# A change to a kernel

A Trainium2 kernel in raw Bass. Each change is traced through the code before it is run; then its result is given, and at the end why.

## The inputs

From the reference program:

~~~python
kernel_name = 'mk_decoder_postln_d1_seqx_r8_e54a5b'
~~~

The reference program's inputs, by name, type and shape:

~~~text
x: float32 [128, 64, 128]
ctx_1024: float32 [128, 64, 128]
L0_attn_W_in: float32 [512, 128]
L0_attn_conv_w: float32 [256, 4]
L0_attn_conv_b: float32 [256]
L0_attn_W_xp: float32 [40, 256]
L0_attn_W_dt: float32 [256, 8]
L0_attn_b_dt: float32 [256]
L0_attn_A_log: float32 [256, 16]
L0_attn_D: float32 [256]
L0_attn_W_out: float32 [128, 256]
L0_xattn_wq_w: float32 [128, 128]
L0_xattn_wq_b: float32 [128]
L0_xattn_wk_w: float32 [128, 128]
L0_xattn_wk_b: float32 [128]
L0_xattn_wv_w: float32 [128, 128]
L0_xattn_wv_b: float32 [128]
L0_xattn_wo_w: float32 [128, 128]
L0_xattn_wo_b: float32 [128]
L0_ffn_router_w: float32 [8, 128]
L0_ffn_fc1_w: float32 [8, 512, 128]
L0_ffn_fc1_b: float32 [8, 512]
L0_ffn_fc2_w: float32 [8, 128, 512]
L0_ffn_fc2_b: float32 [8, 128]
~~~

## The kernel

This version passes the check below. Parts that the changes do not touch are left out, as marked.

~~~python
from contextlib import ExitStack
import concourse.bass as bass
from concourse import mybir
BATCH, SEQ, D = 128, 64, 128
E_IN, NSTATE, NCONV, DTR = 256, 16, 4, 8
HEADS, DH = 16, 8
NEXP, HID = 8, 512
P = 128
TOK = 512
CHUNKS = BATCH * SEQ // TOK
NB = TOK // SEQ
NT = TOK // P
HALVES = E_IN // P
HB4 = HID // P
SLOTS = NSTATE
EPS = 1e-5
START = {"F": 0, "S": 1, "A": 2, "M": 3, "O": 4}
COLS = {}
_n = 0
for _name, _w in [("conv_w", HALVES * NCONV), ("conv_b", HALVES), ("b_dt", HALVES), ("skip_d", HALVES),
                  ("a_log", HALVES * NSTATE), ("bq", 1), ("bk", 1), ("bv", 1), ("b1", NEXP * HB4),
                  ("router", NEXP), ("group_mask", 4), ("head_mask", 4), ("half_mask", 2),
                  ("ident", P), ("w_dt_rows", E_IN), ("select", 32),
                  ("tie_order", NEXP), ("w_xp", HALVES * 104), ("w_in", 2 * E_IN), ("w_out", HALVES * D),
                  ("wq", D), ("wk", D), ("wv", D), ("wo", D)]:
# ... lines 26 to 32 left out
HIDDEN_SLOTS = {0: 0, 1: 4, 4: 8, 5: 12, 8: 16, 9: 20, 12: 24, 13: 28}
PROJECT_SLOTS = {2: 0, 3: 1, 6: 2, 7: 3, 10: 4, 11: 5, 14: 6, 15: 7}
UNITS = NSTATE * HALVES
ADDS = UNITS - HALVES
DECAY_RING, SCAN_RING = 8, 4
# ... lines 38 to 44 stand in the diff
NF = 5
def decoder_layer(nc, x_t, x_tok, ctx_t, params, w1, w2, out):
    F32, F32R, BF16 = mybir.dt.float32, mybir.dt.float32r, mybir.dt.bfloat16
    ALU, ACT, AX = mybir.AluOpType, mybir.ActivationFunctionType, mybir.AxisListType
    ctx = ExitStack()
    with ctx:
# ... lines 51 to 54 left out
        def sem(name):
            return ctx.enter_context(nc.semaphore(name))
# ... lines 57 to 60 left out
        select_bf = sb("select_bf", [96, 32], BF16)
# ... lines 62 to 66 left out
        xt = sb("xt", [P, 2, TOK])
        dt = sb("dt", [P, 2, HALVES, TOK])
        du = sb("du", [P, 2, HALVES, TOK])
        xc = sb("xc", [P, 2, HALVES, TOK])
        bc3 = sb("bc3", [96, 2, TOK], BF16)
        low = sb("low", [P, TOK])
        dt_low, comb_t = low[96:96 + DTR, :], low[0:NEXP, :]
        gz = sb("gz", [P, HALVES, TOK])
        decay = sb("decay", [P, DECAY_RING, TOK])
        state = sb("state", [P, SCAN_RING, TOK])
        c_all = sb("c_all", [P, 2, TOK])
        prod = sb("prod", [P, HALVES, TOK])
        ysum = sb("ysum", [P, 2, HALVES, TOK])
        xtok = sb("xtok", [P, NT, D])
        ctxs = sb("ctxs", [P, TOK])
        x1 = sb("x1", [P, NT, D])
        x1t = sb("x1t", [P, TOK])
# ... lines 84 to 88 left out
        att = sb("att", [P, NT, D])
        mx = sb("mx", [P, 2, 8])
        rden = sb("rden", [P, HEADS])
        x2 = sb("x2", [P, NT, D])
# ... lines 93 to 101 left out
        acc = sb("acc", [P, NT, D])
        obuf = att
        rl = sb("rl", [P, 4, NT, NEXP])
        rm = sb("rm", [P, 6, NT])
        comb = sb("comb", [P, NT, NEXP])
        ones_row = x2t[0:1, 0:P]
        def pc(name, a=0, b=None, rows=P, row0=0):
            lo, hi = COLS[name]
            return par[row0:row0 + rows, lo + a:(hi if b is None else lo + b)]
        ident = pc("ident")
        b_ps, c_ps, f_ps, y_ps = pb("b_ps"), pb("c_ps"), pb("f_ps"), pb("y_ps")
# ... lines 113 to 115 left out
        xt_in, ctx_in, xtok_in, stored = sem("xt_in"), sem("ctx_in"), sem("xtok_in"), sem("stored")
        setup = {n: sem("setup_" + n) for n in ("dve", "act", "pe", "pool")}
        xproj_done = sem("f_ps_filled")
        x_in_done = sem("x_in_copied")
        conv_done = sem("conv_step")
        silu_done = sem("silu_done")
        dtlow_done = sem("dt_low_copied")
        split_done = sem("bc_split_step")
        sp_parts = sem("softplus_parts")
        sp_exp = sem("softplus_exp")
        sp_ln = sem("softplus_ln")
        dt_done = sem("dt_done")
        du_done = sem("du_done")
        b_ready = sem("b_ready")
# ... lines 130 to 136 stand in the diff
        prod_done = sem("prod_done")
        add_done = sem("product_added")
        gate_step = sem("gate_step")
        a_filled = sem("a_ps_filled")
        k_done, v_done, x1t_done = sem("k_done"), sem("v_done"), sem("x1t_done")
# ... lines 142 to 148 left out
        att_done = sem("att_done")
        att_t_done = sem("att_t_done")
        ln_step = [sem(f"ln{i + 1}_step") for i in range(3)]
        ln_rstd = [sem(f"ln{i + 1}_rstd") for i in range(3)]
        ln_out = [sem(f"ln{i + 1}_out") for i in range(3)]
        x1_biased = sem("x1_biased")
# ... lines 155 to 158 left out
        y_filled = sem("y_ps_filled")
        route_step = sem("route_step")
        route_exp = sem("route_exp")
        combt_done = sem("comb_t_done")
        acc_done = sem("acc_done")
        def at(chunk, per, k):
            v = chunk * per + k
            return max(v, 0) if isinstance(v, int) else v
        acc_order = ["e0", "e1", "b2"] + [f"e{e}" for e in range(2, NEXP)]
        LN_STEPS = [NT + 8, NT + 8, NT + 7]
# ... lines 169 to 181 left out
        def a_reader(name):
            return A_READ[a_before(name)][0]
        def a_read(c, name):
            _, per, k = A_READ[a_before(name)]
            return at(c, per, k if A_ORDER.index(name) >= 2 else k - per)
        def a_count(c, name):
            return at(c, NA, A_ORDER.index(name) + 1)
        def a_bank(name):
            return a_ps[A_ORDER.index(name) % 2]
# ... lines 191 to 196 left out
        def y_count(c, name):
            return at(c, NY, Y_ORDER.index(name) + 1)
# ... lines 199 to 246 left out
        def _(pe):
# ... lines 248 to 253 left out
            def hidden(c, units):
                for u in units:
                    pe.wait_ge(gelu_done, at(c, HID_UNITS, u - 1))
                    w_hi, w_lo = w1_hi[:, u * P:(u + 1) * P], w1_lo[:, u * P:(u + 1) * P]
                    pe.matmul(h_ps[u % 2][:], w_hi, x2t_hi[:], start=True, stop=False)
                    pe.matmul(h_ps[u % 2][:], w_lo, x2t_hi[:], start=False, stop=False)
                    if u == 0:
                        pe.wait_ge(x2t_lo_done, at(c, 1, 1))
                    pe.matmul(h_ps[u % 2][:], w_hi, x2t_lo[:], start=False, stop=True).then_inc(h_ready, 1)
            def project(c, e):
                name = f"e{e}"
                pe.wait_ge(y_reader(name), y_read(c, name))
                pe.wait_ge(gelu_done, at(c, HID_UNITS, HB4 * (e + 1)))
                for t in range(NT):
                    for j in range(HB4):
                        u = HB4 * e + j
                        mm = pe.matmul(y_ps[:, t * P:(t + 1) * P], hid[:, u % HID_RING, t * P:(t + 1) * P],
                                       w2s[:, u * D:(u + 1) * D], start=j == 0, stop=j == HB4 - 1)
                mm.then_inc(y_filled, 1)
# ... lines 273 to 286 left out
            def probs_transposed(c, t):
                pe.wait_ge(exp_done, at(c, NT, t + 1))
                for u in range(2):
                    name = f"pt{t}{u}"
                    pe.wait_ge(a_reader(name), a_read(c, name))
                    for k in range(4):
                        hp = 4 * u + k
                        mm = pe.transpose(a_bank(name)[:, k * P:(k + 1) * P],
                                          probs[:, t % 2, hp * P:(hp + 1) * P], ident)
                    mm.then_inc(a_filled, 1)
            def values(c, t):
# ... lines 298 to 302 left out
                for hp in range(8):
                    for s in range(2):
                        mm = pe.matmul(f_ps[s * SEQ:(s + 1) * SEQ, hp * 18:(hp + 1) * 18],
# ... lines 306 to 308 left out
            def q_proj(c, half):
                name = f"q{half}"
                pe.wait_ge(a_reader(name), a_read(c, name))
                if half == 0:
                    pe.wait_ge(x1t_done, at(c, 1, 1))
                pe.matmul(a_bank(name)[:, 0:256], pc("wq"), x1t[:, half * 256:(half + 1) * 256],
                          start=True, stop=True).then_inc(a_filled, 1)
            def v_proj(c, v):
                name = f"v{v}"
                pe.wait_ge(a_reader(name), a_read(c, name))
                for k in range(4):
                    b = 4 * v + k
                    for r in range(2):
                        mm = pe.matmul(a_bank(name)[r * SEQ:(r + 1) * SEQ, k * P:(k + 1) * P],
                                       ctxs[:, b * SEQ:(b + 1) * SEQ], pc("wv"), start=True, stop=True)
                mm.then_inc(a_filled, 1)
            def dt_proj(F, h):
                if h == 0:
                    pe.wait_ge(split_done, at(F, 5, 2))
                    pe.wait_ge(dtlow_done, at(F, 1, 1))
                else:
# ... lines 330 to 350 stand in the diff
                            for h in range(HALVES):
                                if h == 0:
                                    pe.wait_ge(sp_parts, at(F, 4, 0))
                                    pe.wait_ge(att_done, at(F - 2, 4, 0))
                                else:
                                    pe.wait_ge(x_in_done, at(F, 2, 1))
                                pe.matmul(f_ps[:], pc("w_in", h * P, (h + 1) * P), xt[:, p, :],
# ... lines 358 to 371 stand in the diff
                            pe.wait_ge(a_reader("k"), a_read(A, "k"))
                            pe.matmul(a_bank("k")[:], pc("wk"), ctxs[:], start=True, stop=True)\
# ... lines 374 to 405 stand in the diff
                            for t in range(NT):
                                pe.wait_ge(ln_out[1], at(M, 4, t + 1))
                                mm = pe.transpose(y_ps[:, t * P:(t + 1) * P], x2[:, t, :], ident)
                            mm.then_inc(y_filled, 1)
                            pe.wait_ge(x2t_done, at(M, 1, 1))
                            pe.wait_ge(x2t_hi_done, at(M, 1, 1))
                            for t in range(NT):
                                mm = pe.matmul(y_ps[:, t * NEXP:(t + 1) * NEXP], x2t[:, t * P:(t + 1) * P],
                                               pc("router"), start=True, stop=True)
                            mm.then_inc(y_filled, 1)
                        if s == 5:
                            pe.wait_ge(y_reader("comb"), y_read(M, "comb"))
                            pe.wait_ge(route_step, at(M, 19, 19))
                            for t in range(NT):
                                mm = pe.transpose(y_ps[0:NEXP, t * P:(t + 1) * P], comb[:, t, :], ident)
                            mm.then_inc(y_filled, 1)
                        if s == 6:
                            pe.wait_ge(y_reader("b2"), y_read(M, "b2"))
                            pe.wait_ge(combt_done, at(M, 1, 1))
                            for t in range(NT):
# ... lines 426 to 435 stand in the diff
                            pe.wait_ge(gate_step, at(A, 4, 4))
                            for t in range(NT):
                                for h in range(HALVES):
                                    mm = pe.matmul(a_bank("out")[:, t * P:(t + 1) * P],
# ... lines 440 to 483 stand in the diff
        @block.scalar
        def _(act):
            act.wait_ge(par_in, 16)
            act.activation(neg_a[:], pc("a_log"), ACT.Exp).then_inc(setup["act"], 1)
            act.wait_ge(setup["pe"], 1)
            act.activation(bo[:], f_ps[:, 0:D], ACT.Copy).then_inc(setup["act"], 1)
# ... lines 490 to 492 left out
            def decays(S, p, n):
                for h in range(HALVES):
                    u = 2 * n + h
                    act.wait_ge(scan_done, at(S, UNITS, u - DECAY_RING + 1))
                    if u == 0:
                        act.wait_ge(dt_done, at(S, 2, 2))
                    act.activation(per_seq(decay[:, u % DECAY_RING, :])[:, :, 1:],
# ... lines 500 to 516 left out
            def exp_probs(A, t):
                act.wait_ge(shift_done, at(A, 8, 2 * t + 2))
                act.activation(probs[:, t % 2, :], probs[:, t % 2, :], ACT.Exp).then_inc(exp_done, 1)
            def pt_copies(A, t):
                for u in range(2):
                    name = f"pt{t}{u}"
                    act.wait_ge(a_filled, a_count(A, name))
                    act.activation(probs_t[:, 4 * u:4 * u + 4, :], a_bank(name)[:].rearrange("p (k q) -> p k q", k=4),
                                   ACT.Copy).then_inc(pt_done, 1)
            def v_parts(A, v):
                act.wait_ge(a_filled, a_count(A, f"v{v}"))
                src = a_bank(f"v{v}")[:].rearrange("p (b k r d) -> p (b k) r d", b=4, k=8, r=2)
                dst = vv[:, 32 * v:32 * v + 32, :].rearrange("p k (r d) -> p k r d", r=2)
                for r in range(2):
                    act.activation(dst[:, :, r, 0:DH], src[:, :, r, :], ACT.Copy,
                                   scale=pc("half_mask", r, r + 1)).then_inc(v_done, 1)
            def softplus_parts(F, p, h):
                act.wait_ge(xproj_done, at(F, NF, 4 + h))
                if h == 0:
                    act.wait_ge(split_done, at(F, 5, 5))
                act.activation(dt[:, p, h, :], f_ps[:], ACT.Relu, bias=pc("b_dt", h, h + 1)).then_inc(sp_parts, 1)
                act.activation(du[:, p, h, :], f_ps[:], ACT.Abs, bias=pc("b_dt", h, h + 1)).then_inc(sp_parts, 1)
            def iteration(it, p):
                c = chunks_of(it)
                F, S, A, M = (c.get(x) for x in "FSAM")
                for s in range(SLOTS):
                    if S is not None:
                        act.wait_ge(c_ready, at(S, NSTATE, s + 1))
                        act.wait_ge(prod_done, at(S, UNITS, 2 * s - 2))
                        act.activation(c_all[:, s % 2, :], c_ps[:], ACT.Copy).then_inc(c_taken, 1)
                    if M is not None and s == 2:
                        act.wait_ge(route_step, at(M, 19, 13))
                        act.activation(rm[:, 3, :], rm[:, 2, :], ACT.Exp).then_inc(route_exp, 1)
# ... lines 550 to 574 stand in the diff
                        if s == 1:
                            act.wait_ge(a_filled, a_count(A, "k"))
                            for j in range(4):
                                act.activation(km[:, j, :], a_bank("k")[:], ACT.Identity,
                                               scale=pc("head_mask", j, j + 1), bias=kbias[:, j:j + 1])\
                                    .then_inc(k_done, 1)
                        if s == 3:
# ... lines 582 to 602 stand in the diff
                            act.wait_ge(a_filled, a_count(A, "att"))
                            act.activation(x1t[:], a_bank("att")[:], ACT.Copy).then_inc(att_t_done, 1)
                    if F is not None:
                        if s == 5:
# ... lines 607 to 614 stand in the diff
                                act.activation(du[:, p, h, :], du[:, p, h, :], ACT.Exp, scale=-1.0)\
                                    .then_inc(sp_exp, 1)
                        if s == 11:
                            for h in range(HALVES):
                                act.wait_ge(sp_exp, at(F, 2, h + 1))
                                act.activation(du[:, p, h, :], du[:, p, h, :], ACT.Ln, bias=1.0).then_inc(sp_ln, 1)
# ... lines 621 to 631 stand in the diff
            dve.memset(decay[:], 0.0).then_inc(setup["dve"], 1)
            dve.memset(ones_row, 1.0).then_inc(setup["dve"], 1)
            dve.memset(vv[:], 0.0).then_inc(setup["dve"], 1)
            dve.wait_ge(par_in, 16)
            dve.tensor_copy(select_bf[:], pc("select", rows=96)).then_inc(setup["dve"], 1)
            dve.tensor_scalar(kbias[:], pc("head_mask"), pc("bk"), None, ALU.mult).then_inc(setup["dve"], 1)
            dve.wait_ge(setup["dve"], 3)
            for r in range(2):
                one = vv[:, :, r * (DH + 1) + DH]
                dve.tensor_scalar(one, one, pc("half_mask", r, r + 1), None,
                                  ALU.add).then_inc(setup["dve"], 1)
            qv = qscale[:].rearrange("p (g k) -> p g k", k=2)
            dve.tensor_scalar(qv[:, :, 0], pc("group_mask"), float(DH) ** -0.5, None, ALU.mult)\
                .then_inc(setup["dve"], 1)
            dve.tensor_scalar(qv[:, :, 1], pc("group_mask"), pc("bq"), float(DH) ** -0.5, ALU.mult, ALU.mult)\
# ... lines 647 to 654 left out
            def ln_stats(c, i, src, made, made_at):
# ... lines 656 to 671 left out
            def ln_scale(c, i, dst, src):
                dve.wait_ge(ln_rstd[i], at(c, 1, 1))
                for t in range(NT):
                    dve.tensor_scalar(dst[:, t, :], src[:, t, :], ln_mean[:, i, t:t + 1], ln_rs[:, i, t:t + 1],
                                      ALU.subtract, ALU.mult).then_inc(ln_out[i], 1)
# ... lines 677 to 690 left out
            def shift(A, t):
                for u in range(2):
                    name = f"sc{t}{u}"
                    v = a_bank(name)[:].rearrange("p (h k) -> p h k", h=8)
                    dve.wait_ge(a_filled, a_count(A, name))
                    dve.tensor_reduce(mx[:, u, :], v, AX.X, ALU.max).then_inc(max_done, 1)
                    dve.wait_ge(max_done, at(A, 8, 2 * t + u + 1))
                    dve.tensor_tensor(probs[:, t % 2, u * TOK:(u + 1) * TOK].rearrange("p (h k) -> p h k", h=8), v,
                                      mx[:, u, :].unsqueeze(2).to_broadcast([P, 8, SEQ]), ALU.subtract)\
                        .then_inc(shift_done, 1)
            def normalise(A, t):
                v = f_ps[:, 0:HEADS * (DH + 1)].rearrange("p (h d) -> p h d", h=HEADS)
                dve.wait_ge(pv_filled, at(A, 4, t + 1))
                dve.reciprocal(rden[:], v[:, :, DH]).then_inc(rden_done, 1)
                dve.wait_ge(rden_done, at(A, 4, t + 1))
                dve.tensor_tensor(att[:, t, :].rearrange("p (h d) -> p h d", h=HEADS), v[:, :, 0:DH],
                                  rden[:].unsqueeze(2).to_broadcast([P, HEADS, DH]), ALU.mult).then_inc(att_done, 1)
# ... lines 708 to 728 left out
            def weigh_experts(M):
                dve.wait_ge(route_exp, at(M, 1, 1))
                route(M, 14, dve.tensor_scalar, rm[:, 4, :], rm[:, 3, :], 1.0, None, ALU.add)
                route(M, 15, dve.reciprocal, rm[:, 4, :], rm[:, 4, :])
                route(M, 16, dve.tensor_tensor, rm[:, 5, :], rm[:, 3, :], rm[:, 4, :], ALU.mult)
                route(M, 17, dve.tensor_tensor, rl[:, 1], rl[:, 1], over_experts(4), ALU.mult)
                route(M, 18, dve.tensor_tensor, rl[:, 2], rl[:, 2], over_experts(5), ALU.mult)
                route(M, 19, dve.tensor_tensor, comb[:], rl[:, 1], rl[:, 2], ALU.add)
# ... lines 737 to 747 left out
            def split_bc(F, p):
# ... lines 749 to 755 left out
                dve.wait_ge(split_done, at(F, 5, 2))
                dve.tensor_copy(bc3[32:64, p, :], r1[32:64]).then_inc(split_done, 1)
                dve.tensor_copy(t2[64:96], r1[64:96]).then_inc(split_done, 1)
                dve.wait_ge(split_done, at(F, 5, 4))
                dve.tensor_tensor(bc3[64:96, p, :], r1[64:96], t2[64:96], ALU.subtract).then_inc(split_done, 1)
            def iteration(it, p):
                c = chunks_of(it)
                F, S, A, M, O = (c.get(x) for x in "FSAMO")
                for s in range(SLOTS):
                    if S is not None:
                        for h in range(HALVES):
                            u = 2 * s + h
                            if h == 0:
                                if s == 0:
                                    dve.wait_ge(du_done, at(S, 2, 2))
                                dve.wait_ge(b_ready, at(S, NSTATE, s + 1))
# ... lines 772 to 806 stand in the diff
                            dve.tensor_copy(comb_t, y_ps[0:NEXP, :]).then_inc(combt_done, 1)
                        if s == 6:
                            dve.wait_ge(y_filled, y_count(M, "b2"))
                            dve.wait_ge(acc_done, at(M, 9, 2))
                            dve.tensor_tensor(acc[:], y_ps[:].rearrange("p (t d) -> p t d", t=NT), acc[:], ALU.add)\
                                .then_inc(acc_done, 1)
                    if S is not None:
                        for h in range(HALVES):
                            u = 2 * s + h
                            dve.wait_ge(decay_done, at(S, UNITS, u + 1))
                            dve.wait_ge(input_done, at(S, UNITS, u + 1))
# ... lines 818 to 823 stand in the diff
                            dve.wait_ge(add_done, at(A, ADDS, ADDS - 1 + h))
                            dve.scalar_tensor_tensor(y, xc[:, p, h, :], pc("skip_d", h, h + 1), y,
# ... lines 826 to 832 stand in the diff
                        if s == 1:
                            choose_experts(M)
                        if s == 2:
                            weigh_experts(M)
# ... lines 837 to 845 stand in the diff
                            conv_taps(F, p, [(0, 3), (1, 2)])
# ... lines 847 to 859 stand in the diff
                            dve.tensor_tensor(dt[:, p, h, :], dt[:, p, h, :], du[:, p, h, :], ALU.add)\
                                .then_inc(dt_done, 1)
                        for h in range(HALVES):
                            dve.wait_ge(dt_done, at(F, 2, h + 1))
                            dve.tensor_tensor(du[:, p, h, :], dt[:, p, h, :], xc[:, p, h, :], ALU.mult)\
# ... lines 865 to 867 left out
        def _(pool):
# ... lines 869 to 871 left out
            def rstd(c, i):
                pool.wait_ge(ln_step[i], at(c, LN_STEPS[i], LN_STEPS[i]))
                pool.tensor_tensor(ln_rs[:, i, :], ln_ve[:, i, :], half_pow[:], ALU.pow).then_inc(ln_rstd[i], 1)
            def iteration(it, p):
# ... lines 876 to 887 stand in the diff
                            if s == 0:
                                pool.wait_ge(gate_step, at(S - 1, 4, 0))
                            else:
                                pool.wait_ge(add_done, at(S, ADDS, u - 3))
                            if h == 0:
                                pool.wait_ge(c_taken, at(S, NSTATE, s + 1))
                            pool.wait_ge(scan_done, at(S, UNITS, u + 1))
# ... lines 895 to 900 stand in the diff
                                pool.wait_ge(prod_done, at(S, UNITS, 2 * s + h + 1))
                                pool.tensor_tensor(y, y, prod[:, h, :], ALU.add).then_inc(add_done, 1)
                    if M is not None and s == 0:
                        pool.wait_ge(x2t_hi_done, at(M, 1, 1))
# ... lines 905 to 907 left out
                    if A is not None and s == 4:
                        pool.wait_ge(a_filled, a_count(A, "x1t"))
                        pool.tensor_tensor(x1[:], x1[:], bo[:].unsqueeze(1).to_broadcast([P, NT, D]),
                                           ALU.add).then_inc(x1_biased, 1)
            run(pool, iteration)
def kernel(**inputs):
# ... lines 914 to 920 left out
    def put(name, m, row0=0):
        lo = COLS[name][0]
# ... lines 923 to 969 left out
~~~

## The check

Each version is built for the chip and then run in the instruction-level simulator with its race detector on. The run must end, and the outputs must be finite and agree with the reference within bounds. A version can fail by a data race, a semaphore race, a deadlock, NaN or inf, wrong values, a read of memory that it has not written, or a refusal by the build. The simulator fills memory that was never written with NaN and refuses most reads of bytes that still belong to an earlier tile. The race detector takes semaphore waits and drains, with what follows from them, as order. Queue order serves between TensorE's matmuls and transposes, except in the row-tile case below; on another engine it does not order a compute instruction's write after an earlier compute instruction's read, whatever the distance. It also counts as data races, when nothing orders them, two engines on one PSUM bank and 32-partition quadrant, reads included; two matmuls from different row tiles of one tiling mode into one bank and quadrant; and two Pool instructions in which different Q7 cores both read or both write the same 16 partitions, the cores being counted from each operand's start partition. A wait on an engine's compute instruction covers its earlier compute instructions. Most reads of SBUF or PSUM bytes last written under another tensor's name are refused, padding included.

## Change 1, to the kernel above

~~~diff
--- before.py
+++ after.py
@@ -38,7 +38,7 @@
 HID_UNITS = NEXP * HB4
 HID_RING = 8
 A_ORDER = ["k", "out", "v0", "x1t", "q0", "v1", "sc00", "sc01", "sc10", "sc11", "q1", "pt00", "pt01",
-           "pt10", "pt11", "sc20", "sc21", "sc30", "sc31", "pt20", "pt21", "pt30", "pt31", "att", "o"]
+           "sc20", "sc21", "pt10", "pt11", "sc30", "sc31", "pt20", "pt21", "pt30", "pt31", "att", "o"]
 NA = len(A_ORDER)
 Y_ORDER = ["x2t", "router", "e0", "e1", "comb", "b2", "e2", "e3", "e4", "e5", "e6", "e7"]
 NY = len(Y_ORDER)
@@ -130,7 +130,7 @@
         c_ready = sem("c_ps_filled")
         c_taken = sem("c_ps_taken")
         z_filled = sem("z_filled")
-        z_done = sem("z_gate_done")
+        z_step = sem("z_step")
         decay_done = sem("decay_done")
         input_done = sem("scan_input_done")
         scan_done = sem("scan_done")
@@ -330,21 +330,19 @@
                     pe.wait_ge(sp_parts, at(F, 4, 2))
                 pe.matmul(f_ps[:], pc("w_dt_rows", h * P, (h + 1) * P, DTR, 96),
                           dt_low, start=True, stop=True).then_inc(xproj_done, 1)
+            def broadcast(S, q, n):
+                if n == 0:
+                    pe.wait_ge(split_done, at(S, 5, 5))
+                pe.wait_ge(input_done, at(S, UNITS, 2 * n))
+                pe.matmul(b_ps[:], select_bf[:, n:n + 1].to_broadcast([96, P]), bc3[:, q, :],
+                          start=True, stop=True).then_inc(b_ready, 1)
+                pe.wait_ge(c_taken, at(S, NSTATE, n))
+                pe.matmul(c_ps[:], select_bf[:, NSTATE + n:NSTATE + n + 1].to_broadcast([96, P]),
+                          bc3[:, q, :], start=True, stop=True).then_inc(c_ready, 1)
             def iteration(it, p):
                 c = chunks_of(it)
                 F, S, A, M = (c.get(x) for x in "FSAM")
                 for s in range(SLOTS):
-                    if S is not None:
-                        if s == 0:
-                            pe.wait_ge(split_done, at(S, 5, 5))
-                        pe.wait_ge(input_done, at(S, UNITS, 2 * s))
-                        pe.matmul(b_ps[:], select_bf[:, s:s + 1].to_broadcast([96, P]), bc3[:, 1 - p, :],
-                                  start=True, stop=True).then_inc(b_ready, 1)
-                        pe.wait_ge(c_taken, at(S, NSTATE, s))
-                        if s == 6:
-                            pe.wait_ge(z_done, at(S, 2, 2))
-                        pe.matmul(c_ps[:], select_bf[:, NSTATE + s:NSTATE + s + 1].to_broadcast([96, P]),
-                                  bc3[:, 1 - p, :], start=True, stop=True).then_inc(c_ready, 1)
                     if F is not None:
                         if s == 0:
                             pe.wait_ge(xt_in, at(F, 16, 16))
@@ -358,14 +356,12 @@
                                           start=True, stop=True).then_inc(xproj_done, 1)
                         if s == 6:
                             if S is not None:
-                                pe.wait_ge(z_done, at(S, 2, 1))
+                                pe.wait_ge(z_step, at(S, 3, 3))
                             for h in range(HALVES):
                                 pe.wait_ge(silu_done, at(F, 2, h + 1))
                                 mm = pe.matmul(f_ps[0:104, :], pc("w_xp", h * 104, (h + 1) * 104),
                                                xc[:, p, h, :], start=h == 0, stop=h == 1)
                             mm.then_inc(xproj_done, 1)
-                        if s == 8:
-                            dt_proj(F, 1)
                     if A is not None:
                         if s == 0:
                             pe.wait_ge(ctx_in, at(A, 16, 16))
@@ -374,32 +370,30 @@
                                 .then_inc(a_filled, 1)
                         if s == 2:
                             v_proj(A, 0)
-                        if s == 3:
-                            pe.wait_ge(a_reader("x1t"), a_read(A, "x1t"))
-                            for t in range(NT):
-                                pe.wait_ge(ln_out[0], at(A, 4, t + 1))
-                                mm = pe.transpose(a_bank("x1t")[:, t * P:(t + 1) * P], x1[:, t, :], ident)
-                            mm.then_inc(a_filled, 1)
-                        if s == 7:
-                            q_proj(A, 1)
-                            probs_transposed(A, 0)
-                        if s == 9:
-                            scores(A, 2)
-                        if s == 10:
-                            scores(A, 3)
+                        if s == 5:
+                            scores(A, 0)
+                        if s == 6:
+                            scores(A, 1)
                         if s == 11:
                             probs_transposed(A, 2)
                         if s == 12:
                             values(A, 2)
-                            probs_transposed(A, 3)
-                        if s == 13:
-                            values(A, 3)
-                        if s == 14:
-                            pe.wait_ge(a_reader("att"), a_read(A, "att"))
-                            pe.wait_ge(att_done, at(A, 4, 4))
+                        if s == 15:
+                            pe.wait_ge(a_reader("o"), a_read(A, "o"))
+                            pe.wait_ge(att_t_done, at(A, 1, 1))
                             for t in range(NT):
-                                mm = pe.transpose(a_bank("att")[:, t * P:(t + 1) * P], att[:, t, :], ident)
+                                mm = pe.matmul(a_bank("o")[:, t * P:(t + 1) * P], x1t[:, t * P:(t + 1) * P],
+                                               pc("wo"), start=True, stop=True)
                             mm.then_inc(a_filled, 1)
+                    if M is not None:
+                        if s in (1, 4, 8, 9, 12, 13):
+                            hidden(M, range(HIDDEN_SLOTS[s], HIDDEN_SLOTS[s] + 4))
+                        if s in (3, 7, 10, 14, 15):
+                            project(M, PROJECT_SLOTS[s])
+                    if S is not None and s < SLOTS - 1:
+                        broadcast(S, 1 - p, s + 1)
+                    if F is not None and s == SLOTS - 1:
+                        broadcast(F, p, 0)
                     if M is not None:
                         if s == 0:
                             pe.wait_ge(y_reader("x2t"), y_read(M, "x2t"))
@@ -426,10 +420,10 @@
                                 mm = pe.matmul(y_ps[:, t * P:(t + 1) * P], comb_t[:, t * P:(t + 1) * P],
                                                pc("b2_rows", rows=NEXP), start=True, stop=True)
                             mm.then_inc(y_filled, 1)
-                        if s in HIDDEN_SLOTS:
+                        if s in (0, 5):
                             hidden(M, range(HIDDEN_SLOTS[s], HIDDEN_SLOTS[s] + 4))
-                    if F is not None and s == 7:
-                        dt_proj(F, 0)
+                        if s in (2, 6, 11):
+                            project(M, PROJECT_SLOTS[s])
                     if A is not None:
                         if s == 1:
                             pe.wait_ge(a_reader("out"), a_read(A, "out"))
@@ -440,44 +434,58 @@
                                                    gz[:, h, t * P:(t + 1) * P],
                                                    pc("w_out", h * D, (h + 1) * D), start=h == 0, stop=h == 1)
                             mm.then_inc(a_filled, 1)
+                        if s == 3:
+                            pe.wait_ge(a_reader("x1t"), a_read(A, "x1t"))
+                            for t in range(NT):
+                                pe.wait_ge(ln_out[0], at(A, 4, t + 1))
+                                mm = pe.transpose(a_bank("x1t")[:, t * P:(t + 1) * P], x1[:, t, :], ident)
+                            mm.then_inc(a_filled, 1)
                         if s == 4:
                             q_proj(A, 0)
                             v_proj(A, 1)
-                        if s == 5:
-                            scores(A, 0)
-                        if s == 6:
-                            scores(A, 1)
+                        if s == 7:
+                            q_proj(A, 1)
+                    if F is not None and s == 7:
+                        dt_proj(F, 0)
+                    if A is not None:
+                        if s == 7:
+                            probs_transposed(A, 0)
                         if s == 8:
+                            scores(A, 2)
+                        if s == 9:
                             if F is not None:
                                 pe.wait_ge(sp_parts, at(F, 4, 4))
                             if F is None and S is not None:
-                                pe.wait_ge(z_done, at(S, 2, 1))
+                                pe.wait_ge(z_step, at(S, 3, 3))
                             if F is None and S is None:
                                 pe.wait_ge(att_done, at(A, 4, 0))
                             values(A, 0)
                             probs_transposed(A, 1)
-                        if s == 9:
+                        if s == 10:
                             values(A, 1)
-                    if S is not None and s == 4:
-                        if F is not None:
+                            scores(A, 3)
+                        if s == 12:
+                            probs_transposed(A, 3)
+                        if s == 13:
+                            values(A, 3)
+                        if s == 14:
+                            pe.wait_ge(a_reader("att"), a_read(A, "att"))
+                            pe.wait_ge(att_done, at(A, 4, 4))
+                            for t in range(NT):
+                                mm = pe.transpose(a_bank("att")[:, t * P:(t + 1) * P], att[:, t, :], ident)
+                            mm.then_inc(a_filled, 1)
+                    if S is not None and s in (2, 4):
+                        if s == 4:
+                            pe.wait_ge(z_step, at(S, 3, 1))
+                        if s == 2 and F is not None:
                             pe.wait_ge(x_in_done, at(F, 2, 2))
-                        else:
+                        if s == 2 and F is None:
                             pe.wait_ge(att_done, at(S - 1, 4, 0))
-                        pe.matmul(f_ps[:], pc("w_in", E_IN, E_IN + P), xt[:, 1 - p, :],
+                        lo = E_IN + (s // 2 - 1) * P
+                        pe.matmul(f_ps[:], pc("w_in", lo, lo + P), xt[:, 1 - p, :],
                                   start=True, stop=True).then_inc(z_filled, 1)
-                    if S is not None and s == 5:
-                        pe.wait_ge(c_taken, at(S, NSTATE, 6))
-                        pe.matmul(c_ps[:], pc("w_in", E_IN + P, E_IN + 2 * P), xt[:, 1 - p, :],
-                                  start=True, stop=True).then_inc(z_filled, 1)
-                    if M is not None and s in PROJECT_SLOTS:
-                        project(M, PROJECT_SLOTS[s])
-                    if A is not None and s == 14:
-                        pe.wait_ge(a_reader("o"), a_read(A, "o"))
-                        pe.wait_ge(att_t_done, at(A, 1, 1))
-                        for t in range(NT):
-                            mm = pe.matmul(a_bank("o")[:, t * P:(t + 1) * P], x1t[:, t * P:(t + 1) * P],
-                                           pc("wo"), start=True, stop=True)
-                        mm.then_inc(a_filled, 1)
+                    if F is not None and s == 8:
+                        dt_proj(F, 1)
             pe.wait_ge(setup["dve"], SETUP_DVE)
             pe.wait_ge(w2_in, 16)
             run(pe, iteration)
@@ -550,25 +558,37 @@
                     if S is not None:
                         for n in DECAY_SLOTS.get(s, []):
                             decays(S, 1 - p, n)
-                    if F is not None and s == 0:
-                        for h in range(HALVES):
-                            act.wait_ge(xproj_done, at(F, NF, h + 1))
-                            if h == 0:
-                                act.wait_ge(input_done, at(F - 1, UNITS, 0))
-                            act.activation(du[:, p, h, :], f_ps[:], ACT.Copy).then_inc(x_in_done, 1)
-                    if F is not None and s == 6:
-                        act.wait_ge(xproj_done, at(F, NF, 3))
-                        act.activation(dt_low, f_ps[96:96 + DTR, :], ACT.Copy).then_inc(dtlow_done, 1)
-                    if F is not None and s == 8:
-                        softplus_parts(F, p, 1)
+                        if s == 3:
+                            act.wait_ge(z_filled, at(S, 2, 1))
+                            act.wait_ge(a_filled, a_count(S - 1, "out"))
+                            act.activation(gz[:, 0, :], f_ps[:], ACT.Copy).then_inc(z_step, 1)
+                    if F is not None:
+                        if s == 0:
+                            for h in range(HALVES):
+                                act.wait_ge(xproj_done, at(F, NF, h + 1))
+                                if h == 0:
+                                    act.wait_ge(input_done, at(F - 1, UNITS, 0))
+                                act.activation(du[:, p, h, :], f_ps[:], ACT.Copy).then_inc(x_in_done, 1)
+                        if s == 6:
+                            act.wait_ge(xproj_done, at(F, NF, 3))
+                            act.activation(dt_low, f_ps[96:96 + DTR, :], ACT.Copy).then_inc(dtlow_done, 1)
+                        if s in (8, 9):
+                            softplus_parts(F, p, s - 8)
                     if M is not None and s == 0:
                         act.wait_ge(y_filled, y_count(M, "x2t"))
                         act.wait_ge(h_ready, at(M, HID_UNITS, 0))
                         act.activation(x2t_hi[:], y_ps[:], ACT.Copy).then_inc(x2t_hi_done, 1)
                         act.activation(x2t[:], y_ps[:], ACT.Copy).then_inc(x2t_done, 1)
-                    if A is not None and s == 4:
-                        act.wait_ge(a_filled, a_count(A, "x1t"))
-                        act.activation(x1t[:], a_bank("x1t")[:], ACT.Copy).then_inc(x1t_done, 1)
+                    if A is not None:
+                        if s == 4:
+                            act.wait_ge(a_filled, a_count(A, "x1t"))
+                            act.activation(x1t[:], a_bank("x1t")[:], ACT.Copy).then_inc(x1t_done, 1)
+                        if s == 5:
+                            v_parts(A, 1)
+                        if s == 8:
+                            pt_copies(A, 0)
+                        if s == 10:
+                            pt_copies(A, 1)
                     if M is not None and s in HIDDEN_SLOTS:
                         gelus(M, range(HIDDEN_SLOTS[s], HIDDEN_SLOTS[s] + 4))
                     if A is not None:
@@ -582,21 +602,16 @@
                             v_parts(A, 0)
                         if s == 4:
                             q_parts(A, 0)
-                        if s == 5:
-                            v_parts(A, 1)
                         if s == 6:
                             exp_probs(A, 0)
                         if s == 7:
+                            exp_probs(A, 1)
                             q_parts(A, 1)
-                            pt_copies(A, 0)
-                            exp_probs(A, 1)
-                        if s == 8:
-                            pt_copies(A, 1)
                         if s == 10:
                             exp_probs(A, 2)
                         if s == 11:
+                            pt_copies(A, 2)
                             exp_probs(A, 3)
-                            pt_copies(A, 2)
                         if s == 12:
                             pt_copies(A, 3)
                         if s == 14:
@@ -607,8 +622,6 @@
                             for h in range(HALVES):
                                 act.wait_ge(conv_done, at(F, 8, 7 + h))
                                 act.activation(xc[:, p, h, :], xc[:, p, h, :], ACT.Silu).then_inc(silu_done, 1)
-                        if s == 7:
-                            softplus_parts(F, p, 0)
                         if s == 10:
                             for h in range(HALVES):
                                 act.wait_ge(sp_parts, at(F, 4, 2 * h + 2))
@@ -621,11 +634,10 @@
                         for n in FIRST_DECAYS.get(s, []):
                             decays(F, p, n)
                     if S is not None and s == 5:
-                        for h in range(HALVES):
-                            act.wait_ge(z_filled, at(S, 2, h + 1))
-                            if h == 0:
-                                act.wait_ge(a_filled, a_count(S - 1, "out"))
-                            act.activation(gz[:, h, :], (c_ps if h else f_ps)[:], ACT.Silu).then_inc(z_done, 1)
+                        act.wait_ge(z_step, at(S, 3, 1))
+                        act.activation(gz[:, 0, :], gz[:, 0, :], ACT.Silu).then_inc(z_step, 1)
+                        act.wait_ge(z_filled, at(S, 2, 2))
+                        act.activation(gz[:, 1, :], f_ps[:], ACT.Silu).then_inc(z_step, 1)
             run(act, iteration)
         @block.vector
         def _(dve):
@@ -772,35 +784,29 @@
                             dve.wait_ge(prod_done, at(S, UNITS, u - SCAN_RING + 1))
                             dve.tensor_tensor(state[:, u % SCAN_RING, :], b_ps[:], du[:, 1 - p, h, :], ALU.mult)\
                                 .then_inc(input_done, 1)
-                    if O is not None and s == 0:
-                        combine(O, NEXP - 1)
+                    if O is not None:
+                        if s == 0:
+                            combine(O, NEXP - 1)
+                        if s == 3:
+                            dve.wait_ge(stored, at(O, 16, 0))
+                            ln_scale(O, 2, obuf, acc)
+                    if M is not None and s and s - 1 in PROJECT_SLOTS:
+                        combine(M, PROJECT_SLOTS[s - 1])
                     if M is not None and s == 0:
                         ln_scale(M, 1, x2, x2)
                     if A is not None:
-                        if s == 2:
-                            dve.wait_ge(a_filled, a_count(A, "out"))
-                            dve.wait_ge(xtok_in, at(A, 16, 16))
-                            dve.tensor_tensor(x1[:], a_bank("out")[:].rearrange("p (t d) -> p t d", t=NT), xtok[:],
-                                              ALU.add).then_inc(ln_step[0], 1)
-                            ln_stats(A, 0, x1, ln_step[0], at(A, LN_STEPS[0], 1))
                         if s == 3:
                             ln_scale(A, 0, x1, x1)
-                        if s == 9:
+                        if s in (7, 9, 11):
+                            shift(A, (s - 5) // 2)
+                        if s == 10:
                             if O is not None:
                                 dve.wait_ge(stored, at(O, 16, 16))
                             normalise(A, 0)
-                        if s == 10:
+                        if s == 11:
                             normalise(A, 1)
-                        if s == 12:
-                            normalise(A, 2)
-                        if s == 15:
-                            dve.wait_ge(a_filled, a_count(A, "o"))
-                            dve.wait_ge(x1_biased, at(A, 1, 1))
-                            dve.tensor_tensor(x2[:], a_bank("o")[:].rearrange("p (t d) -> p t d", t=NT), x1[:],
-                                              ALU.add).then_inc(ln_step[1], 1)
-                            ln_stats(A, 1, x2, ln_step[1], at(A, LN_STEPS[1], 1))
-                    if F is not None and s == 7:
-                        split_bc(F, p)
+                        if s == 14:
+                            normalise(A, 3)
                     if M is not None:
                         if s == 5:
                             dve.wait_ge(y_filled, y_count(M, "comb"))
@@ -818,6 +824,8 @@
                             dve.tensor_tensor_scan(state[:, u % SCAN_RING, :], decay[:, u % DECAY_RING, :],
                                                    state[:, u % SCAN_RING, :], 0.0, ALU.mult, ALU.add)\
                                 .then_inc(scan_done, 1)
+                    if F is not None and s == 7:
+                        split_bc(F, p)
                     if A is not None and s == 0:
                         for h in range(HALVES):
                             y = ysum[:, p, h, :]
@@ -826,7 +834,7 @@
                                                      ALU.mult, ALU.add).then_inc(gate_step, 1)
                         for h in range(HALVES):
                             dve.wait_ge(gate_step, at(A, 4, h + 1))
-                            dve.wait_ge(z_done, at(A, 2, h + 1))
+                            dve.wait_ge(z_step, at(A, 3, h + 2))
                             dve.tensor_tensor(gz[:, h, :], ysum[:, p, h, :], gz[:, h, :], ALU.mult)\
                                 .then_inc(gate_step, 1)
                     if M is not None:
@@ -837,9 +845,6 @@
                     if O is not None:
                         if s == 1:
                             ln_stats(O, 2, acc, acc_done, at(O, 9, 9))
-                        if s == 3:
-                            dve.wait_ge(stored, at(O, 16, 0))
-                            ln_scale(O, 2, obuf, acc)
                     if F is not None:
                         if s == 4:
                             dve.wait_ge(gate_step, at(F - 2, 4, 4))
@@ -847,13 +852,22 @@
                         if s == 5:
                             conv_taps(F, p, [(2, 1), (3, 0)])
                     if A is not None:
-                        for t, slot in enumerate((6, 7, 9, 10)):
-                            if s == slot:
-                                shift(A, t)
-                        if s == 13:
-                            normalise(A, 3)
-                    if M is not None and s - 1 in PROJECT_SLOTS:
-                        combine(M, PROJECT_SLOTS[s - 1])
+                        if s == 2:
+                            dve.wait_ge(a_filled, a_count(A, "out"))
+                            dve.wait_ge(xtok_in, at(A, 16, 16))
+                            dve.tensor_tensor(x1[:], a_bank("out")[:].rearrange("p (t d) -> p t d", t=NT), xtok[:],
+                                              ALU.add).then_inc(ln_step[0], 1)
+                            ln_stats(A, 0, x1, ln_step[0], at(A, LN_STEPS[0], 1))
+                        if s == 6:
+                            shift(A, 0)
+                        if s == 12:
+                            normalise(A, 2)
+                        if s == 15:
+                            dve.wait_ge(a_filled, a_count(A, "o"))
+                            dve.wait_ge(x1_biased, at(A, 1, 1))
+                            dve.tensor_tensor(x2[:], a_bank("o")[:].rearrange("p (t d) -> p t d", t=NT), x1[:],
+                                              ALU.add).then_inc(ln_step[1], 1)
+                            ln_stats(A, 1, x2, ln_step[1], at(A, LN_STEPS[1], 1))
                     if F is not None and s == 12:
                         for h in range(HALVES):
                             dve.wait_ge(sp_ln, at(F, 2, h + 1))
@@ -876,12 +890,6 @@
                 c = chunks_of(it)
                 S, A, M, O = (c.get(x) for x in "SAMO")
                 for s in range(SLOTS):
-                    if O is not None and s == 2:
-                        rstd(O, 2)
-                    if A is not None and s == 2:
-                        rstd(A, 0)
-                    if A is not None and s == 15:
-                        rstd(A, 1)
                     if S is not None:
                         for h in range(HALVES):
                             u = 2 * s + h
@@ -895,6 +903,13 @@
                             pool.tensor_tensor(prod[:, h, :] if s else ysum[:, 1 - p, h, :],
                                                state[:, u % SCAN_RING, :], c_all[:, s % 2, :], ALU.mult)\
                                 .then_inc(prod_done, 1)
+                    if O is not None and s == 2:
+                        rstd(O, 2)
+                    if A is not None and s == 2:
+                        rstd(A, 0)
+                    if A is not None and s == 15:
+                        rstd(A, 1)
+                    if S is not None:
                         for h in range(HALVES):
                             y = ysum[:, 1 - p, h, :]
                             if s:
~~~

### Trace

1. Hunks, in order.
 - `A_ORDER`: sc20/sc21 move ahead of pt10/pt11 (a_ps banks, `a_filled` counts).
 - `z_done` (2 per chunk) becomes `z_step` (3 per chunk).
 - PE: new helper `broadcast` issues b_ps/c_ps one slot ahead. z gate on c_ps removed. x-projection waits `z_step` 3. dt_proj(1) goes to the slot end.
 - PE: scores 0 and 1, pt2, values 2 and "o" go ahead of the M work. hidden/project are split into early and late groups. Other A work is re-slotted. Both z matmuls use f_ps at s = 2 and 4.
 - ACT: copy of z0 to gz at s 3. softplus at 8 and 9. x1t, v1, pt0, pt1 copies go ahead of the gelus. Silu of gz at s 5.
 - DVE: combine, O scale, some shifts and normalises go ahead of the scans. x1 sum, shift 0, normalise 2 and x2 sum go after them. split_bc goes after the scans.
 - Pool: rstd goes after the products.

2. Does PE fill a_ps in the new `A_ORDER`? By slot: k(0), out(1), v0(2), x1t(3), q0 v1(4), sc0(5), sc1(6), q1 pt0(7), sc2(8), pt1(9), sc3(10), pt2(11), pt3(12), att(14), o(15). It matches the list, so counts and bank parity agree.

3. Broadcasts: n = s+1 at slots 0 to 14, n = 0 of chunk F at slot 15. With F = 0, `input_done` ≥ 0. With F = 1, it waits for 32, which is the last input of chunk 0, made by DVE at s 15. `bc3[:, p]` is read as `1 - p` in the next iteration, the same half. b_ps is freed by `input_done` 2n and c_ps by `c_taken` n. c_ps no longer carries z. Closed by those two waits.

4. f_ps sequence with all chunks present: x-in at 0, z0 at 2 after `x_in_done` 2, z1 at 4 after `z_step` 3S+1 (the ACT copy at s 3), x-projection at 6 after `z_step` 3S+3, dt_proj(0), dt_proj(1) after `sp_parts` 2, values(0) at 9 after `sp_parts` 4. Each writer waits for the previous reader. With F absent, z0 waits `att_done` 4(S-1), every normalise of earlier iterations.

5. gz: the copy at s 3 waits for `a_count(S - 1, "out")`, so the PE reads of gz are over. The in-place Silu waits `z_step` 1. The gate waits for 3A+2 and 3A+3, matching Silu h 0 and h 1. The counts agree.

6. probs[t%2] and probs_t. shift(2) overwrites probs[0], which pt0 reads. It waits for sc20, issued on PE after pt01, and a wait covers earlier PE instructions. shift(3) waits for sc30, after pt11. pt_copies(1) waits for pt10, after values(0). mx reuse: sc10 reuses sc00's bank, so its fill follows that shift. sc20 follows pt00, which had to wait for sc11's shift. These are ordered.

7. Cross-engine order at s 5 with A and M present. PE: scores(0), broadcast(6), comb, hidden 12..15. sc01 takes v1's bank and needs v_parts(1), now early in ACT s 5. That sits after the decays, whose slot table is left out, so nothing is concluded there. DVE s 5 waits for comb after its inputs, which satisfy broadcast(6) first. No cycle shows in the printed lines.

8. At s 6 the new PE order is: x-projection, `scores(A, 1)`, broadcast(7), then in the M block `y_reader("b2")`, `combt_done`, the b2 matmuls, `mm.then_inc(y_filled, 1)`, then project(2). Question: what does scores(1) need? sc10 is index 8 and shares bank 0 with sc00 at index 6. The body of `scores` is left out, but every printed a_ps filler has the wait `pe.wait_ge(a_reader(name), a_read(c, name))` ahead of its matmuls or transposes. The reader of sc00 is `shift(A, 0)`, which increments `shift_done`. For A = 1 that means `shift_done` ≥ 9, and chunk 0 leaves 8.

9. Where does DVE issue shift(A, 0)? Only under `if s == 6: shift(A, 0)` in the late A block, since the early `s in (7, 9, 11)` gives t = 1, 2, 3. Earlier in the same slot, before the scans, stands `if s == 6: dve.wait_ge(y_filled, y_count(M, "b2"))`. For M = 0 the count is 6 (x2t, router, e0, e1, comb, b2). After comb, PE has posted 5, and the sixth is b2 itself, which stands on PE behind scores(1).

10. The cycle, at iteration 3 (F 3, S 2, A 1, M 0): PE in scores(1) waits for DVE's shift of sc00. DVE is in order and sits at the b2 wait. b2 is behind scores(1) in the PE queue. Could another increment release either wait? `shift_done` rises only in shift, and `y_filled` only on PE. Neither can move. Before the change scores(1) stood in the late A block, after b2, so DVE could pass b2 and reach shift(0). Iteration 2 has no M, so it escapes.

11. Remaining slots. At s 7 shift(1) is early and needs sc10/sc11 from PE s 6. At s 9 pt1 needs shift(2), early on DVE with sc20 from PE s 8. At s 11 pt2 needs shift(3), early with sc30 from s 10. At s 12 normalise(2) is late, with values(2) early. At s 15 "o" waits for the att copy of ACT s 14. These close. Only shift(0) was left late while its dependent moved early.

12. Pool: rstd(A, 0) now follows the s 2 products and waits for DVE's late s 2 statistics. DVE s 3 then waits for rstd. No loop.

13. Weighing: no race or wrong value turned up in the printed lines ahead of iteration 3. The s 6 cycle does not depend on timing. If the unseen `scores` lacked the bank wait, sc10 would race with the shift, but the printed bank protocol makes that unlikely. The forecast is a hang at iteration 3, slot 6.

Verdict before the run: it deadlocks (chance of passing: 3 in 100).

### Result

The version deadlocked.

~~~text
DeadlockException: Deadlock detected!
simulate(): machine quiescent with 42 timeline(s) still parked — deadlock:
  core 0 I-10246: parked on SemWait { wait: SyncWait { sync_type: semaphore, id: 129, ant_name: Some("scan_done"), wait_mode: sem_ge_imm, wait_value: Some(77), wait_reg: None }, receive_overhead_ns: 35 }
  core 0 I-11302: parked on SemWait { wait: SyncWait { sync_type: semaphore, id: 125, ant_name: Some("z_filled"), wait_mode: sem_ge_reg, wait_value: None, wait_reg: Some("SP_tmp_83") }, receive_overhead_ns: 0 }
  core 0 I-4800: parked on SemWait { wait: SyncWait { sync_type: semaphore, id: 139, ant_name: Some("shift_done"), wait_mode: sem_ge_imm, wait_value: Some(10), wait_reg: None }, receive_overhead_ns: 8 }
  core 0 I-7266: parked on SemWait { wait: SyncWait { sync_type: semaphore, id: 161, ant_name: Some("y_ps_filled"), wait_mode: sem_ge_imm, wait_value: Some(6), wait_reg: None }, receive_overhead_ns: 11 }
  core 0 I-828: parked on SemWait { wait: SyncWait { sync_type: semaphore, id: 139, ant_name: Some("shift_done"), wait_mode: sem_ge_imm, wait_value: Some(9), wait_reg: None }, receive_overhead_ns: 29 }
[cut]
~~~

## Trying a fix

Steps 8 to 10 found this fault. Likely owners: `shift_done` 9 is PE in `scores(A, 1)`, 10 is ACT in `exp_probs(A, 0)`, `y_ps_filled` 6 is DVE before b2, and `scan_done` 77 is Pool at u = 12. `shift(A, 0)` must precede DVE's b2 wait.

~~~diff
--- before.py
+++ after.py
@@ -798,5 +798,5 @@
                         if s == 3:
                             ln_scale(A, 0, x1, x1)
-                        if s in (7, 9, 11):
+                        if s in (6, 7, 9, 11):
                             shift(A, (s - 5) // 2)
                         if s == 10:
@@ -859,6 +859,4 @@
                                               ALU.add).then_inc(ln_step[0], 1)
                             ln_stats(A, 0, x1, ln_step[0], at(A, LN_STEPS[0], 1))
-                        if s == 6:
-                            shift(A, 0)
                         if s == 12:
                             normalise(A, 2)
~~~

At s = 6, `(s - 5) // 2` is 0, so DVE runs shift 0 before waiting for b2. Its scores come from PE slot 5; PE already parked beyond them, so they are filled. Then `scores(A, 1)` and b2 can follow, while counts and `mx` order stay the same. Slots 7 to 15 close in the printed lines. The risk is a race or wait that the hang hid, above all in the left-out decay slots. Chance of passing: 80 in 100.

The patched version passed the check.

The run confirms that the slot-6 cycle is gone, and the check found no second fault behind it; the patched version was not run on a chip. The patch cures the fault. It gives up the late place of `shift(A, 0)`, which now precedes the slot's scans. "`shift(A, 0)` must precede DVE's b2 wait" names an order, not the sole cure: by the printed lines `scores(A, 1)` could instead return behind b2 on the PE (not run).

## Why change 1 failed

The rule that decides the case comes from the code and the message: each queue is in order, and two waits on two queues can never end when each one's only producer stands behind the other.

A chip would hang too: the Trainium skill's page on debugging hangs names unsatisfiable semaphore waits as a cause (not run). In the original kernel `scores(A, 1)` stood after b2 on the PE, so the late shift did no harm.

The trace in hindsight. The right cause was reached, and steps 8 to 10 decided it. Step 1 is false in part as a list of moves: `shift(A, 0)` already stood after the scans before the change (step 11 rightly says it was left late), and pt2, values 2 and the x1t copy already stood ahead of the work that it names. The forecast does not rest on those items. Step 8 inferred the bank wait in the left-out body of `scores` from the other fillers; the parked wait on `shift_done` at 9 supports it. Step 7 left the ACT decay slots open; the deadlock message fits a stop in slot 6, and the patched version ran to the end. Step 11 is consistent with the patched version, which keeps those later slots. The trace named no second fault, and the run of the patched version showed none.

To carry over. When work on one in-order engine queue is moved ahead of other work in a slot, list what each moved item waits for, and check that its producer on the other engine does not stand behind a wait for something the move left later.
